# A change to a kernel

A Trainium2 kernel in raw Bass. Each change is traced through the code before it is run; then its result is given, and at the end why.

## The reference

~~~python
import numpy as np
import jax
import jax.numpy as jnp
def _softmax(x, axis=-1):
    return jax.nn.softmax(x, axis=axis)
def _gelu(x):
    return jax.nn.gelu(x, approximate=True)
def _silu(x):
    return jax.nn.silu(x)
def _sigmoid(x):
    return jax.nn.sigmoid(x)
def _layernorm(x, axis=-1, eps=1e-05):
    m = jnp.mean(x, axis=axis, keepdims=True)
    v = jnp.var(x, axis=axis, keepdims=True)
    return (x - m) / jnp.sqrt(v + eps)
def _scatter_add(tgt, idx, src, axis=0):
    return tgt.at[idx].add(src)
def _segment_sum(src, seg, n):
    return jax.ops.segment_sum(src, seg, n)
kernel_name = 'mk_conv_preact_d2_conv_nchw256_r4_98800e'
def setup_inputs(seed: int=0):
    np.random.seed(seed)
    _w = jnp.asarray
    def _rec_inputs():
        import jax
        import jax.numpy as jnp
        _gk = jax.random.key(seed)
        x = -8.268e-05 + 0.9999 * jax.random.normal(jax.random.fold_in(_gk, 1), (16, 64, 56, 56), jnp.float32)
        return x
    x = _rec_inputs()
    def _L0_conv_setup():
        import jax, jax.numpy as jnp
        import numpy as np
        B, C, H, W = (16, 64, 56, 56)
        HEADS, DH, WS = (16, 16, 7)
        EPS = 1e-06
        key = jax.random.key(seed)
        k1, k2, k3 = jax.random.split(key, 3)
        return {'x': jax.random.normal(k1, (B, C, H, W), jnp.float32), 'bn_gamma': jnp.ones((C,), jnp.float32), 'bn_beta': jnp.zeros((C,), jnp.float32), 'bn_mean': jnp.zeros((C,), jnp.float32), 'bn_var': jnp.ones((C,), jnp.float32), 'qk_w': jax.random.normal(k2, (2 * C, C), jnp.float32) * 0.02, 'v_w': jax.random.normal(k3, (C, C), jnp.float32) * 0.02}
    _L0_conv_all = _L0_conv_setup()
    _L0_conv_in = {k: v for k, v in _L0_conv_all.items() if k in ('bn_gamma', 'bn_beta', 'bn_mean', 'bn_var', 'qk_w', 'v_w')}
    del _L0_conv_all
    def _L1_conv_setup():
        import jax, jax.numpy as jnp
        import numpy as np
        KSIZE = 5
        PAD = 2
        DILATE = 1
        STRIDE = 1
        NHEADS = 8
        def extract_patches(x, ksize=KSIZE, pad=PAD, dilate=DILATE, stride=STRIDE):
            N, D, H, W = x.shape
            xp = jnp.pad(x, ((0, 0), (0, 0), (pad, pad), (pad, pad)))
            Ho = (H + 2 * pad - dilate * (ksize - 1) - 1) // stride + 1
            Wo = (W + 2 * pad - dilate * (ksize - 1) - 1) // stride + 1
            slices = []
            for i in range(ksize):
                for j in range(ksize):
                    r0, c0 = (i * dilate, j * dilate)
                    slices.append(xp[:, :, r0:r0 + (Ho - 1) * stride + 1:stride, c0:c0 + (Wo - 1) * stride + 1:stride])
            return jnp.stack(slices, axis=2)
        key = jax.random.key(seed)
        k1, k2 = jax.random.split(key)
        N, D, H, W = (8, 64, 56, 56)
        outC = 64
        x = jax.random.normal(k1, (N, D, H, W), dtype=jnp.float32)
        w_out = jax.random.normal(k2, (outC, D), dtype=jnp.float32) * (1.0 / np.sqrt(D))
        b_out = jnp.zeros((outC,), dtype=jnp.float32)
        return {'x': x, 'w_out': w_out, 'b_out': b_out}
    _L1_conv_all = _L1_conv_setup()
    _L1_conv_in = {k: v for k, v in _L1_conv_all.items() if k in ('w_out', 'b_out')}
    del _L1_conv_all
    return {'x': x, 'L0_conv_bn_gamma': _L0_conv_in['bn_gamma'], 'L0_conv_bn_beta': _L0_conv_in['bn_beta'], 'L0_conv_bn_mean': _L0_conv_in['bn_mean'], 'L0_conv_bn_var': _L0_conv_in['bn_var'], 'L0_conv_qk_w': _L0_conv_in['qk_w'], 'L0_conv_v_w': _L0_conv_in['v_w'], 'L1_conv_w_out': _L1_conv_in['w_out'], 'L1_conv_b_out': _L1_conv_in['b_out']}
def reference(x, L0_conv_bn_gamma, L0_conv_bn_beta, L0_conv_bn_mean, L0_conv_bn_var, L0_conv_qk_w, L0_conv_v_w, L1_conv_w_out, L1_conv_b_out):
    import jax
    import jax.numpy as jnp
    def _L0_conv_ref(x, bn_gamma, bn_beta, bn_mean, bn_var, qk_w, v_w):
        import jax, jax.numpy as jnp
        import numpy as np
        B, C, H, W = (16, 64, 56, 56)
        HEADS, DH, WS = (16, 16, 7)
        EPS = 1e-06
        Bb, Cc, Hh, Ww = x.shape
        scale = DH ** (-0.5)
        inv = bn_gamma / jnp.sqrt(bn_var + EPS)
        xn = (x - bn_mean[:, None, None]) * inv[:, None, None] + bn_beta[:, None, None]
        n1, n2 = (Hh // WS, Ww // WS)
        t = xn.reshape(Bb, Cc, WS, n1, WS, n2).transpose(0, 3, 5, 2, 4, 1)
        tok = t.reshape(Bb * n1 * n2, WS * WS, Cc)
        qk = (tok @ qk_w.T).reshape(-1, WS * WS, 2, HEADS, DH)
        q = qk[:, :, 0].transpose(0, 2, 1, 3)
        k = qk[:, :, 1].transpose(0, 2, 1, 3)
        attn = jax.nn.softmax(jnp.einsum('bhqd,bhkd->bhqk', q, k) * scale, axis=-1)
        v = jax.nn.relu(tok @ v_w.T).reshape(-1, WS * WS, HEADS, DH).transpose(0, 2, 1, 3)
        o = jnp.einsum('bhqk,bhkd->bhqd', attn, v)
        o = o.transpose(0, 2, 1, 3).reshape(Bb, n1, n2, WS, WS, Cc)
        out = o.transpose(0, 5, 3, 1, 4, 2).reshape(Bb, Cc, Hh, Ww)
        return out
    def _L1_conv_ref(x, w_out, b_out):
        import jax, jax.numpy as jnp
        import numpy as np
        KSIZE = 5
        PAD = 2
        DILATE = 1
        STRIDE = 1
        NHEADS = 8
        def extract_patches(x, ksize=KSIZE, pad=PAD, dilate=DILATE, stride=STRIDE):
            N, D, H, W = x.shape
            xp = jnp.pad(x, ((0, 0), (0, 0), (pad, pad), (pad, pad)))
            Ho = (H + 2 * pad - dilate * (ksize - 1) - 1) // stride + 1
            Wo = (W + 2 * pad - dilate * (ksize - 1) - 1) // stride + 1
            slices = []
            for i in range(ksize):
                for j in range(ksize):
                    r0, c0 = (i * dilate, j * dilate)
                    slices.append(xp[:, :, r0:r0 + (Ho - 1) * stride + 1:stride, c0:c0 + (Wo - 1) * stride + 1:stride])
            return jnp.stack(slices, axis=2)
        N, D, H, W = x.shape
        K2 = KSIZE * KSIZE
        hdim = D // NHEADS
        patches = extract_patches(x)
        p = patches.reshape(N, NHEADS, hdim, K2, H, W)
        q = x.reshape(N, NHEADS, hdim, 1, H, W)
        scores = (p * q).sum(axis=2, keepdims=True)
        att = jax.nn.softmax(scores, axis=3)
        out = (p * att).sum(axis=3).reshape(N, D, H, W)
        out = jnp.einsum('ndhw,od->nohw', out, w_out) + b_out[None, :, None, None]
        return out
    def _gn(v, G=32, eps=1e-05):
        B_, C_, H_, W_ = v.shape
        g = v.reshape(B_, G, C_ // G, H_, W_)
        m = jnp.mean(g, axis=(2, 3, 4), keepdims=True)
        s = jnp.var(g, axis=(2, 3, 4), keepdims=True)
        return ((g - m) / jnp.sqrt(s + eps)).reshape(v.shape)
    def _ln_c(v, eps=1e-06):
        m = jnp.mean(v, axis=1, keepdims=True)
        s = jnp.var(v, axis=1, keepdims=True)
        return (v - m) / jnp.sqrt(s + eps)
    def _ln_t(v, eps=1e-05):
        m = jnp.mean(v, axis=-1, keepdims=True)
        s = jnp.var(v, axis=-1, keepdims=True)
        return (v - m) / jnp.sqrt(s + eps)
    def _to_tokens(v):
        B_, C_, H_, W_ = v.shape
        return v.reshape(B_, C_, H_ * W_).transpose(0, 2, 1)
    def _from_tokens(t, like):
        B_, C_, H_, W_ = like.shape
        return t.transpose(0, 2, 1).reshape(B_, C_, H_, W_)
    x = x + _L0_conv_ref(_gn(x), L0_conv_bn_gamma, L0_conv_bn_beta, L0_conv_bn_mean, L0_conv_bn_var, L0_conv_qk_w, L0_conv_v_w)
    x = x + _L1_conv_ref(_gn(x), L1_conv_w_out, L1_conv_b_out)
    return x
_drawn_inputs = setup_inputs
def setup_inputs(seed=0):
    import zlib
    import numpy as np
    out = dict(_drawn_inputs(seed))
    spreads = {'L0_conv_bn_gamma': (1.0, 0.6),
     'L0_conv_bn_beta': (0.0, 0.8),
     'L0_conv_bn_mean': (0.0, 0.8),
     'L0_conv_bn_var': (1.0, 0.6),
     'L1_conv_b_out': (0.0, 0.1)}
    factors = {'L0_conv_qk_w': 8.0, 'L0_conv_v_w': 3.025}
    for name, (base, spread) in spreads.items():
        noise = np.random.default_rng([zlib.crc32(name.encode()), seed]).standard_normal(out[name].shape)
        drawn = base * np.exp(spread * noise) if base else spread * noise
        out[name] = jnp.asarray(drawn.astype(out[name].dtype))
    for name, factor in factors.items():
        out[name] = (out[name] * factor).astype(out[name].dtype)
    return out
~~~

## The kernel

This version passes the check below. Parts that the changes do not touch are left out, as marked.

~~~python
from contextlib import ExitStack
import concourse.bass as bass
from concourse import mybir
F32 = mybir.dt.float32
ALU = mybir.AluOpType
ACT = mybir.ActivationFunctionType
AX_X = mybir.AxisListType.X
P = 128
B, C, H, W = 16, 64, 56, 56
HW = H * W
BP = B // 2
BANK = 512
WS = 7
NI = H // WS
S = WS * WS
SP = 64
ELT = 4 * S
UT = 2 * ELT
HEADS_R = 8
HEADS_T = HEADS_R // 2
UNITS = BP * NI
VW = 48
ATT_SCALE = 16 ** -0.5
# ... lines 24 to 31 left out
KS = 5
R = 2
RG = 8
GR = H // RG
HR = GR + 2 * R
WP = W + 2 * R
HALO = HR * WP
RAW = HR * W
PIX = GR * W
LH = 8
# ... lines 42 to 86 stand in the diff
    order = []
# ... lines 88 to 104 stand in the diff
V_ORDER = [step for step in VECTOR_ORDER if step[0] == "value"]
RING_AT = {step: n for n, step in enumerate(RING_ORDER)}
V_AT = {step: n for n, step in enumerate(V_ORDER)}
LOADS = [("s", 0, 0), ("s", 0, 1), ("v", 0, 0), ("v", 0, 1), ("s", 1, 0), ("s", 1, 1)]
for j in range(LH - 1):
    LOADS += [("v", j + 1, 0)] + [("s", j + 2, a) for a in range(2) if j + 2 < LH] + [("v", j + 1, 1)]
# ... lines 111 to 118 stand in the diff
    earlier = [m for m in range(n) if RAW_SLOT[m] == RAW_SLOT[n]]
    return earlier[-1] if earlier else None
def merge_orders():
    TIMES = {"max": 4.6, "sub": 2.25, "reciprocal": 2.65}
    engine_of, time_of, needs, lag_of = {}, {}, {}, {}
    todo = {"dve": list(VECTOR_ORDER), "pool": list(POOL_ORDER), "pe": [], "act": []}
    def add(eng, step, time, after, lag=0.1):
        engine_of[step], time_of[step], needs[step], lag_of[step] = eng, time, [a for a in after if a], lag
        if eng in ("pe", "act"):
            todo[eng].append(step)
    def last_of(j, half):
        return [s for s in V_ORDER + RING_ORDER if s[:3] == ("value", j, half)]
    for n, step in enumerate(RING_ORDER):
        kind, j = step[:2]
        freed = ("sum", RING_ORDER[n - S_RING]) if n >= S_RING else None
        if kind == "score":
            rows, cols = shape_of(step[2])
            columns = GROUPS * rows * cols
            after = [freed, ("pixels", "s", j, step[3], GROUPS + 1)]
# ... lines 138 to 187 stand in the diff
            steps = last_of(j, half)
            for s in steps:
                earlier = None
                if s in RING_AT and RING_AT[s] > 0:
                    earlier = ("sum", RING_ORDER[RING_AT[s] - 1])
                elif s in V_AT and V_AT[s]:
                    earlier = ("sum", V_ORDER[V_AT[s] - 1])
                add("pe", ("sum", s), 1.0, [s, before, earlier])
    for n, (kind, j, a) in enumerate(LOADS):
        for piece in range(GROUPS + 2):
# ... lines 198 to 201 left out
            also = [s for s in RING_ORDER if s[:3] == ("value", j - 1, a)][-1:] if kind == "v" else []
            add("act", ("pixels", kind, j, a, piece), 0.9 if piece < GROUPS else 0.7,
                [free, ("pixels", kind, j, a, piece - 1) if piece else None,
                 ("pixels",) + LOADS[free_raw(n)] + (GROUPS - 1,) if free_raw(n) is not None else None] + also,
# ... lines 206 to 212 stand in the diff
            for step in (steps[:1] if eng in ("dve", "pool") else steps):
                if any(a not in end for a in needs[step]):
                    continue
                ready = max([end[a] for a in needs[step]], default=0.0) + lag_of[step]
# ... lines 217 to 219 left out
        (start, _, _), eng, step = best
        todo[eng].remove(step)
        free[eng] = end[step] = start + time_of[step]
        orders[eng].append(step)
    sync = [(end[("pixels",) + LOADS[free_raw(n)] + (GROUPS - 1,)], ("load", n)) for n in range(SLOTS_AT_FIRST, len(LOADS))]
# ... lines 225 to 239 stand in the diff
    attn_rows = attn_dram.rearrange("b2 c bp rg n -> (b2 c) bp (rg n)")
    with ExitStack() as ctx:
        def sem(name):
            return ctx.enter_context(nc.semaphore(name))
        consts = ctx.enter_context(nc.sbuf_tensor("consts", [P, 2400], F32))
        arena = ctx.enter_context(nc.sbuf_tensor("arena", [P, ROOM], F32))
        PS = ctx.enter_context(nc.psum_tensor("PS", [P, 8, BANK], F32))
# ... lines 247 to 251 left out
        def room(n):
            used[1] += n
            assert used[1] <= ROOM, used[1]
            return arena[:, used[1] - n:used[1]]
        ident = const(P)
# ... lines 257 to 277 left out
        no_rows = const(R * W)
        t_scale, t_bias, t_tmp = const(BP), const(BP), const(BP)
        fold = w_nat_all[:, PIX:PIX + GROUP]
        par_s = chunk_stats[:, 0:2 * 2 * LH * GROUPS].rearrange("p (n q g) -> p n q g", n=2, g=GROUPS)
        xs = room(BP * HW).rearrange("p (b n) -> p b n", b=BP)
# ... lines 283 to 294 left out
        raw = [room(CH * RAW) for _ in range(2)]
        xs_halves = room(2 * GROUPS * HALO).rearrange("p (a g h w) -> p a g h w", a=2, g=GROUPS, h=HR)
        sc = [room(NK * PIX).rearrange("p (k n) -> p k n", k=NK)]
        early_pairs = used[1] // HW
        ring = [room(TILE) for _ in range(S_RING)]
        xv = room(HD * HALO).rearrange("p (c h w) -> p c h w", c=HD, h=HR)
# ... lines 301 to 306 stand in the diff
        used[1] = 0
        x1_in = [room(HW) for _ in range(BP)]
        at_in = [room(HW) for _ in range(BP)]
        x_loaded = [sem(f"x_loaded{i}") for i in range(BP)]
# ... lines 311 to 340 left out
        added = sem("added")
        pair_ready = sem("pair_ready")
        sel_done = sem("sel_done")
        row_par_ready = sem("row_par_ready")
# ... lines 345 to 358 stand in the diff
        lsub_done = sem("lsub_done")
        lexp_done = sem("lexp_done")
        total_done = sem("total_done")
        lden_done = sem("lden_done")
# ... lines 363 to 369 left out
        o_stored = [sem(f"o_stored{half}") for half in range(2)]
# ... lines 371 to 376 left out
        def unit_pixels(u):
            off = (u // NI) * HW + (u % NI) * W
# ... lines 379 to 397 left out
        def await_ring_tile(eng, step):
            n = RING_AT[step]
            if n < 2 * S_TILES:
                eng.wait_ge(dve_score, n + 1)
            else:
                eng.wait_ge(pool_tile, n + 1 - 2 * S_TILES)
        def await_scores_made(eng, j, a):
            await_ring_tile(eng, ("score", j, S_TILES - 1, a))
        def await_half_made(eng, j, half):
            eng.wait_ge(v_made, 1 + max(n for n, step in enumerate(V_ORDER) if step[:3] == ("value", j, half)))
            if POOL_SHARE[j][half]:
                await_ring_tile(eng, ("value", j, half, POOL_SHARE[j][half][-1]))
        def await_half_summed(eng, j, half):
            eng.wait_ge(v_summed, 1 + max(n for n, step in enumerate(V_ORDER) if step[:3] == ("value", j, half)))
            if POOL_SHARE[j][half]:
                eng.wait_ge(ring_summed, 1 + RING_AT[("value", j, half, POOL_SHARE[j][half][-1])])
        def await_room_for_half(eng, j, half):
            if j:
                eng.wait_ge(o_stored[half], STORES * j)
# ... lines 417 to 428 stand in the diff
        def over_channels(weight):
            return weight.rearrange("p (h w) -> p h w", w=W).unsqueeze(1).to_broadcast([P, CH, GR, W])
        def by_channel(tile):
            return tile.rearrange("p (c h w) -> p c h w", c=CH, h=GR)
        @block.sync
        def _(sp):
            sp.dma_start(xs[:, 0, :], x_rows[:, 0, :]).then_inc(x_loaded[0], 16)
            sp.wait_ge(w_zeroed, 1)
            for b2 in range(2):
                rows = slice(b2 * C, (b2 + 1) * C)
                sp.dma_start(w_nat[b2][:, rows], qk_w).then_inc(par_loaded, 16)
                sp.dma_start(w_nat[2][rows, rows], v_w).then_inc(par_loaded, 16)
                sp.dma_start(w_nat[3][rows, rows], w_out).then_inc(par_loaded, 16)
                for n, v in enumerate((bn_gamma, bn_beta, bn_mean, bn_var, b_out)):
                    sp.dma_start(par[rows, n:n + 1], v.rearrange("(c o) -> c o", o=1)).then_inc(par_loaded, 16)
# ... lines 444 to 469 stand in the diff
                    sp.wait_ge(scaled[RAW_SLOT[n]], RAW_TURN[n])
                if LOADS[n][0] == "s":
                    for g in range(GROUPS):
                        load_for_scores(n, g)
                else:
                    load_for_values(n)
            def spread(j):
                sp.wait_ge(lden_done, j + 1)
                if j:
                    sp.wait_ge(out_scaled, 2 * j)
                for i in range(GROUPS):
                    for c in range(CH):
                        sp.dma_start(lden_of_rows[c * GROUP:(c + 1) * GROUP, i],
                                     lden[i * GROUP:(i + 1) * GROUP]).then_inc(lden_spread, 16)
            def store_half(j, half):
                if (j, half) == LATE:
                    sp.wait_ge(out_norm, 1)
                else:
# ... lines 488 to 515 stand in the diff
            def reload_x1(bp):
                sp.dma_start(x1_in[bp], x1_dram[:, bp, :]).then_inc(x1_reloaded[bp], 16)
            def reload_early():
                for a in range(2):
                    await_scores_made(sp, LH - 1, a)
                sp.wait_ge(total_done, LH - 1)
                sp.wait_ge(weight_placed, V_AT[V_ORDER[-1]] + 1 - sum(step[1] == LH - 1 for step in V_ORDER))
# ... lines 523 to 548 left out
        def _(pool):
# ... lines 550 to 599 left out
            def expand_keys(k, up):
                b2, e = k // 2, k % 2
# ... lines 602 to 616 left out
                        pool.wait_ge(s_done, 4 * u + k - 3)
                    expand_keys(k, up)
                    if k == 1 and not (isinstance(u, int) and u < 2):
                        add_residual(u - 2, up)
# ... lines 621 to 627 stand in the diff
                i = nc.gpsimd.memset(q[:, :, :, R + W:WP], 0.0)
            i.then_inc(pads_zeroed, 1)
            pool.wait_ge(pads_zeroed, 1)
            def room_in_ring(step):
                if RING_AT[step] >= S_RING:
                    pool.wait_ge(ring_summed, RING_AT[step] + 1 - S_RING)
            def score_product(step):
                _, j, t, a = step
# ... lines 636 to 638 left out
                tile, x_part, by = score_operands(step)
                nc.gpsimd.tensor_tensor(tile, x_part, by, ALU.mult).then_inc(pool_tile, 1)
            def value_product(step):
                _, j, half, k = step
                pool.wait_ge(xv_ready[half], j + 1)
# ... lines 644 to 651 stand in the diff
                nc.gpsimd.tensor_tensor(o_loc[half], o_loc[half], lden_of_rows, ALU.mult).then_inc(out_scaled, 1)
            for step in POOL_ORDER:
                if step[0] == "score":
                    score_product(step)
# ... lines 656 to 660 left out
        def _(act):
# ... lines 662 to 727 left out
            def normalise_pixels(kind, j, a, piece):
# ... lines 729 to 737 left out
                if piece < CH:
                    if kind == "s":
                        scale, bias = (par_s[:, m, 2 * j + a, piece:piece + 1] for m in range(2))
                    else:
                        chan = j * HD + a * CH + piece
                        scale, bias = (row_par[:, m * C + chan:m * C + chan + 1] for m in range(2))
                    i = nc.scalar.activation(dst[:, piece, :, R:R + W], buf[:, piece], ACT.Identity, bias=bias, scale=scale)
                    if piece == CH - 1:
                        i.then_inc(scaled[RAW_SLOT[n]], 1)
                    return
                end = piece - CH
                if end == 0:
                    act.wait_ge(scaled[RAW_SLOT[n]], RAW_TURN[n] + 1)
                h = (0, R + GR)[end]
                rows = dst[:, :, h:h + R, R:R + W]
# ... lines 753 to 780 stand in the diff
                v = sc[j % 2][:, m * KS:(m + 1) * KS, :].rearrange("p k n -> p (k n)")
                nc.scalar.activation(v, v, ACT.Exp).then_inc(lexp_done, 1)
            def place_weight(n):
                _, j, _, k = V_ORDER[n]
                if k % KS == 0 or n == 0 or V_ORDER[n - 1][2] != V_ORDER[n][2]:
                    act.wait_ge(lexp_done, SUB_PARTS * j + k // KS + 1)
                if n >= W_BANKS:
                    act.wait_ge(v_made, n + 1 - W_BANKS)
                nc.scalar.activation(PS[:, 2 + n % W_BANKS, 0:PIX], sc[j % 2][:, k, :], ACT.Copy).then_inc(weight_placed, 1)
            def evict_half(j, half):
                await_half_summed(act, j, half)
                await_room_for_half(act, j, half)
                nc.scalar.activation(o_loc[half], PS[:, 4:8, 0:PIX], ACT.Copy).then_inc(evicted, 1)
            for step in ORDERS["act"]:
                if step[0] == "pixels":
# ... lines 796 to 801 stand in the diff
                    place_weight(step[1])
                else:
                    evict_half(*step[1:])
        @block.vector
        def _(dve):
# ... lines 807 to 931 left out
            for g in range(GROUPS):
                for c in range(CH):
                    src = PS[g * GROUP:(g + 1) * GROUP, 2, 0:2 * C].rearrange("p (n q c) -> p n q c", n=2, c=CH)
# ... lines 935 to 938 left out
            def score_product(task):
                _, j, t, a = task
                if t == 0:
                    dve.wait_ge(xs_ready[a], 1)
                if RING_AT[task] >= S_RING:
                    dve.wait_ge(ring_summed, RING_AT[task] + 1 - S_RING)
                tile, x_part, by = score_operands(task)
# ... lines 946 to 952 stand in the diff
                                        AX_X, ALU.max).then_inc(lmax_done, 1)
            def subtract_part(j, m):
                if m == 0:
                    dve.wait_ge(lmax_done, MAX_PARTS * (j + 1))
# ... lines 957 to 959 left out
            def value_product(task):
                _, j, half, k = task
# ... lines 962 to 1001 left out
        def _(pe):
# ... lines 1003 to 1108 left out
            nc.tensor.transpose(PS[0:2 * BP, 1, 0:P], g_pair, ident).then_inc(sel_done, 1)
            pe.wait_ge(pair_ready, 2)
            for n in range(2):
                for b2 in range(2):
# ... lines 1113 to 1144 stand in the diff
                _, j, half, k = task
                if task in V_AT:
                    n = V_AT[task]
                    pe.wait_ge(v_made, n + 1)
                    tile = v_tiles[n % V_RING]
                else:
                    await_ring_tile(pe, task)
# ... lines 1152 to 1156 left out
                for i in range(GROUPS):
                    for c in range(CH):
                        src, dst = slice(i * GROUP, (i + 1) * GROUP), slice(c * GROUP, (c + 1) * GROUP)
                        mm = nc.tensor.matmul(PS[dst, 4 + i, 0:PIX], ident[src, src], tile[src, c * PIX:(c + 1) * PIX],
                                              start=done == 0, stop=done == NK - 1)
                mm.then_inc(v_summed if task in V_AT else ring_summed, 1)
            for step in ORDERS["pe"]:
                if step[0] == "total":
                    total(*step[1:])
# ... lines 1166 to 1173 stand in the diff
                    if bp:
                        pe.wait_ge(fin_ready, 2 * bp + g - 1)
                    for k in range(4 * g, 4 * g + 4):
                        i = nc.tensor.matmul(PS[:, k, 0:PIX], wout_T, at_in[bp][:, k * PIX:(k + 1) * PIX],
# ... lines 1178 to 1181 left out
def kernel(**inputs):
# ... lines 1183 to 1188 left out
    for name in _INS:
        a = _np.ascontiguousarray(inputs[name])
        arrays[f"in_{name}_dram"] = a
        args.append(nc.dram_tensor(f"in_{name}_dram", a.shape, _mybir.dt.from_np(a.dtype), kind="ExternalInput").ap())
    args.append(nc.dram_tensor("out_dram", (B, C, H, W), _mybir.dt.float32, kind="ExternalOutput").ap())
# ... lines 1194 to 1196 left out
~~~

## The check

Each version is built for the chip and then run in the instruction-level simulator with its race detector on. The run must end, and the outputs must be finite and agree with the reference within bounds. A version can fail by a data race, a semaphore race, a deadlock, NaN or inf, wrong values, a read of memory that it has not written, or a refusal by the build. The simulator fills memory that was never written with NaN and refuses most reads of bytes that still belong to an earlier tile.

## Change 1, to the kernel above

~~~diff
--- before.py
+++ after.py
@@ -42,45 +42,38 @@
 HD = C // LH
 NK = KS * KS
 CH = HD // 2
-TILE = CH * (GR + R) * (W + R)
-HALF_PLANE = [(0, 0), (0, 1), (0, 2)] + [(dy, dx) for dy in (1, 2) for dx in range(-2, 3)]
+TILE = CH * (GR + R) * W
+HALF_PLANE = [(dy, dx) for dy in (2, 1) for dx in range(-2, 3)] + [(0, 2), (0, 1), (0, 0)]
 ALL_SHIFTS = [(dy, dx) for dy in range(-2, 3) for dx in range(-2, 3)]
 def slot_of(dy, dx):
     return (dy + R) * KS + dx + R
-def region(dy, dx):
-    rows = GR + dy
-    c0 = min(R, R - dx)
-    return R - dy, rows, c0, W + abs(dx)
-def segments(rows, cols):
-    if rows * cols <= BANK:
-        return [(0, rows)]
-    half = (rows + 1) // 2
-    return [(0, half), (half, rows)]
+def mirrored_columns(dx):
+    return max(0, dx), max(0, -dx), W - abs(dx)
 S_TILES = len(HALF_PLANE)
-UNITS_OF = [(t, s) for t, (dy, dx) in enumerate(HALF_PLANE) for s in range(len(segments(*region(dy, dx)[1::2])))]
-S_UNITS = len(UNITS_OF)
 GROUPS = 4
 GROUP = P // GROUPS
-STORES = 16 * GROUPS * CH
+STORES = 16 * GROUPS
 ROOM = 50800
+LINE = R * W + BP * HW
 SPREADS = 16 * GROUPS * GROUPS
 MAX_PARTS, SUB_PARTS = 4, KS
 S_RING, V_RING = 3, 3
 W_BANKS = 2
-RECIPROCAL_AT = 47
+RECIPROCAL_AT = 5
 SCALE_AT = [1, 3]
-SHARE_AT = [9, 17]
-POOL_SHARE = [[range(0), range(0)]] * (LH - 1) + [[range(16, NK), range(16, NK)]]
+SHARE_AT = 10
+POOL_SHARE = [[(16, 17), (21, 22)]] * (LH - 1) + [[range(18, NK), range(15, NK)]]
 LATE = (LH - 1, 1)
 def shape_of(t):
-    _, rows, _, cols = region(*HALF_PLANE[t])
-    return rows, cols
+    return GR + HALF_PLANE[t][0], W
+def t_dy(t):
+    return HALF_PLANE[t][0]
 def vector_order():
     order = [("score", 0, t, a) for t in range(S_TILES) for a in range(2)]
     for j in range(LH):
         order += [("max", j, m) for m in range(MAX_PARTS)] + [("sub", j, m) for m in range(SUB_PARTS)]
         own = [("value", j, half, k) for half in range(2) for k in range(NK) if k not in POOL_SHARE[j][half]]
-        at = RECIPROCAL_AT * len(own) // (2 * NK)
+        at = len(own) - RECIPROCAL_AT
         order += own[:at] + [("reciprocal", j)] + own[at:]
     return order + [("norm",) + LATE]
 def pool_order():
@@ -88,17 +81,17 @@
     for j in range(1, LH + 1):
         own = [[("value", j - 1, half, k) for k in POOL_SHARE[j - 1][half]] for half in range(2)]
         if j == LH:
-            order += own[0][:2] + [("scale", j - 2, 0), ("scale", j - 2, 1)] + own[0][2:] + own[1] + [("scale", LH - 1, 0)]
+            order += [("scale", j - 2, 0), ("scale", j - 2, 1)] + own[0] + own[1] + [("scale", LH - 1, 0)]
             break
         for n, (t, a) in enumerate((t, a) for t in range(S_TILES) for a in range(2)):
             if j > 1 and n in SCALE_AT:
                 order.append(("scale", j - 2, SCALE_AT.index(n)))
             order.append(("score", j, t, a))
-            for half in range(2):
-                if n >= SHARE_AT[half] and (n - SHARE_AT[half]) % 2 == 0:
-                    order += own[half][:1]
-                    own[half] = own[half][1:]
-        assert not own[0] and not own[1]
+            if n >= SHARE_AT and (n - SHARE_AT) % 2 == 0:
+                order += own[0][:1]
+                own[0] = own[0][1:]
+        order += own[1]
+        assert not own[0]
     return order
 VECTOR_ORDER, POOL_ORDER = vector_order(), pool_order()
 RING_ORDER = VECTOR_ORDER[:2 * S_TILES] + [step for step in POOL_ORDER if step[0] != "scale"]
@@ -111,8 +104,7 @@
 SLOTS_AT_FIRST = 4
 RAW_SLOT = [n if n < SLOTS_AT_FIRST else n % 2 for n in range(len(LOADS))]
 RAW_TURN = [RAW_SLOT[:n].count(slot) for n, slot in enumerate(RAW_SLOT)]
-EARLY_DMAS = 2 * GROUPS * CH
-LOAD_DMAS = [EARLY_DMAS if n == 0 else GROUPS * CH if kind == "s" else 2 for n, (kind, _, _) in enumerate(LOADS)]
+LOAD_DMAS = [GROUPS if kind == "s" else 2 for kind, _, _ in LOADS]
 def loaded_by(n):
     return 16 * sum(LOAD_DMAS[m] for m in range(n + 1) if RAW_SLOT[m] == RAW_SLOT[n])
 def free_raw(n):
@@ -138,50 +130,43 @@
             if n < 2 * S_TILES:
                 add("dve", step, 0.15 + 1.04e-3 * columns, after)
             else:
-                add("pool", step, 0.25 + 1.95e-3 * columns, after)
+                add("pool", step, 0.15 + (1.7 if t_dy(step[2]) == 0 else 2.2 if HALF_PLANE[step[2]][1] == 0 else 1.82) * 1e-3 * columns, after)
         else:
-            add("pool", step, 3.3, [freed, ("pixels", "v", j, step[2], CH + 1), ("exp", j, step[3] // KS)])
+            add("pool", step, 3.0, [freed, ("pixels", "v", j, step[2], CH + 1), ("exp", j, step[3] // KS)])
     for n, step in enumerate(V_ORDER):
-        add("dve", step, 1.8, [("sum", V_ORDER[n - V_RING]) if n >= V_RING else None, ("weight", n),
+        add("dve", step, 1.76, [("sum", V_ORDER[n - V_RING]) if n >= V_RING else None, ("weight", n),
                                ("pixels", "v", step[1], step[2], CH + 1)])
-        add("act", ("weight", n), 0.52, [("exp", step[1], step[3] // KS), V_ORDER[n - W_BANKS] if n >= W_BANKS else None])
+        add("act", ("weight", n), 0.48, [("exp", step[1], step[3] // KS), V_ORDER[n - W_BANKS] if n >= W_BANKS else None])
     for j in range(LH):
         for m in range(MAX_PARTS):
-            add("dve", ("max", j, m), TIMES["max"], [("copy", j, S_UNITS - 1)])
+            add("dve", ("max", j, m), TIMES["max"], [("copy", j, S_TILES - 1)])
         for m in range(SUB_PARTS):
             add("dve", ("sub", j, m), TIMES["sub"], [("max", j, MAX_PARTS - 1)])
             add("act", ("exp", j, m), 1.85, [("sub", j, m)])
-        add("dve", ("reciprocal", j), TIMES["reciprocal"], [("total", j, NK - 1)])
+        add("dve", ("reciprocal", j), TIMES["reciprocal"], [("total", j, SUB_PARTS - 1)])
         for half in range(2):
             summed = [("sum", s) for s in last_of(j, half)]
             if (j, half) == LATE:
                 add("dve", ("norm", j, half), 1.85, summed + [("reciprocal", j)], 3.0)
                 continue
             add("act", ("evict", j, half), 1.6, summed + [("scale", j - 1, half) if j else None], 0.1)
-            add("pool", ("scale", j, half), 3.4, [("evict", j, half), ("reciprocal", j)], 5.0)
-        for k in range(NK):
-            add("pe", ("total", j, k), 0.72, [("exp", j, k // KS), ("sub", j, SUB_PARTS - 1), ("total", j, k - 1) if k else None])
-        for u, (t, s) in enumerate(UNITS_OF):
+            add("pool", ("scale", j, half), 3.0, [("evict", j, half), ("reciprocal", j)], 5.0)
+        for m in range(SUB_PARTS):
+            add("pe", ("total", j, m), 3.4, [("exp", j, m), ("sub", j, SUB_PARTS - 1), ("total", j, m - 1) if m else None])
+        cleared = [("total", j - 2, SUB_PARTS - 1)] if j >= 2 else [("pixels", "v", 0, 1, CH + 1)]
+        if j >= 2:
+            cleared += [("weight", n) for n, v in enumerate(V_ORDER) if v[1] == j - 2][-1:]
+            cleared += [s for s in RING_ORDER if s[:2] == ("value", j - 2)][-1:]
+        add("act", ("borders", j), 1.0, cleared)
+        for t in range(S_TILES):
             rows, cols = shape_of(t)
-            lo, hi = segments(rows, cols)[s]
-            last = s == len(segments(rows, cols)) - 1
-            before = ("copy", j, u - 1) if u else ("copy", j - 1, S_UNITS - 1) if j else None
+            before = ("copy", j, t - 1) if t else ("copy", j - 1, S_TILES - 1) if j else None
             for a in range(2):
-                made = ("score", j, t, a)
-                here = ("sum", made) if last else ("part", made)
-                n = RING_AT[made]
-                earlier = ("sum", RING_ORDER[n - 1]) if n and not (a == 1 and not last) else None
-                if last and a == 0:
-                    earlier = ("part", ("score", j, t, 1)) if s else earlier
-                if a == 1 and not last:
-                    earlier = ("part", ("score", j, t, 0))
-                add("pe", here, 0.3 + 1.67e-3 * (hi - lo) * cols, [made, before, earlier], 1.0 if j else 0.1)
-            ends = ("sum", ("score", j, t, 1)) if last else ("part", ("score", j, t, 1))
-            copies = 1 if t == 0 else 2
-            add("act", ("copy", j, u), copies * (0.2 + 0.83e-3 * min(PIX, (hi - lo) * W)),
-                [ends] + ([("weight", n) for n, v in enumerate(V_ORDER) if v[1] == j - 2][-1:] if j >= 2 else [])
-                + ([("total", j - 2, NK - 1)] if j >= 2 else [("pixels", "v", 0, 1, GROUPS + 1)])
-                + ([s for s in RING_ORDER if s[:2] == ("value", j - 2)][-1:] if j >= 2 else []), 0.6 if j else 0.1)
+                n = RING_AT[("score", j, t, a)]
+                add("pe", ("sum", ("score", j, t, a)), 0.2 + 1.67e-3 * rows * cols,
+                    [("score", j, t, a), before, ("sum", RING_ORDER[n - 1]) if n else None], 0.6 if j else 0.1)
+            add("act", ("copy", j, t), (1 if HALF_PLANE[t] == (0, 0) else 2) * 0.5,
+                [("sum", ("score", j, t, 1)), ("borders", j)], 0.4 if j else 0.1)
     for j in range(LH):
         for half in range(2):
             before = ("evict", j, 0) if half else ("evict", j - 1, 1) if j else None
@@ -206,7 +191,7 @@
                 0.3 + (10.0 if free_raw(n) is not None and not piece else 0.0))
     end, free = {}, {eng: 0.0 for eng in todo}
     orders = {eng: [] for eng in todo}
-    rank = {"weight": 0, "exp": 1, "evict": 1, "sum": 0, "part": 1, "copy": 2, "total": 3, "pixels": 4}
+    rank = {"weight": 0, "exp": 1, "evict": 1, "sum": 0, "copy": 2, "total": 3, "borders": 3, "pixels": 4}
     while any(todo.values()):
         best = None
         for eng, steps in todo.items():
@@ -225,15 +210,16 @@
     sync += [(end[("reciprocal", j)], ("spread", j)) for j in range(LH)]
     sync += [(end[("norm", j, half) if (j, half) == LATE else ("scale", j, half)], ("store", j, half))
              for j in range(LH) for half in range(2)]
-    sync.append((max(end[("score", LH - 1, S_TILES - 1, 1)], end[("total", LH - 2, NK - 1)],
+    sync.append((max(end[("score", LH - 1, S_TILES - 1, 1)], end[("total", LH - 2, SUB_PARTS - 1)],
                      end[("weight", V_AT[("value", LH - 1, 0, 0)] - 1)], end[("pixels",) + LOADS[-1] + (GROUPS - 1,)]),
                  ("reload",)))
     orders["sp"] = [step for _, step in sorted(sync)]
     return orders
 ORDERS = merge_orders()
 def build(nc, x, bn_gamma, bn_beta, bn_mean, bn_var, qk_w, v_w, w_out, b_out, out):
-    x1_flat = nc.dram_tensor("x1_dram", (1, 2 * C * BP * HW + 2 * R * W), F32).ap()
-    x1_dram = x1_flat[0:1, R * W:R * W + 2 * C * BP * HW].rearrange("o (p bp n) -> p (o bp) n", p=2 * C, bp=BP)
+    x1_flat = nc.dram_tensor("x1_dram", (1, 2 * C * LINE + R * W), F32).ap()
+    x1_lines = x1_flat[0:1, 0:2 * C * LINE].rearrange("o (p n) -> p (o n)", p=2 * C)
+    x1_dram = x1_lines[:, R * W:].rearrange("p (bp n) -> p bp n", bp=BP)
     attn_dram = nc.dram_tensor("attn_dram", (2, C, BP, RG, PIX), F32).ap()
     x_rows = x.rearrange("(bp b2) c h w -> (b2 c) bp (h w)", b2=2)
     out_rows = out.rearrange("(bp b2) c h w -> (b2 c) bp (h w)", b2=2)
@@ -301,6 +287,7 @@
         sc.append(room(NK * PIX).rearrange("p (k n) -> p k n", k=NK))
         raw += [sc[1].rearrange("p k n -> p (k n)")[:, n * CH * RAW:(n + 1) * CH * RAW] for n in range(2)]
         v_tiles = [room(CH * PIX) for _ in range(V_RING)]
+        room(2)
         lden_of_rows = room(GROUPS * PIX).rearrange("p (i n) -> p i n", i=GROUPS)
         o_loc = [room(CH * PIX).rearrange("p (c n) -> p c n", c=CH) for _ in range(2)]
         smax, lsum = PS[:, 1, 0:PIX], PS[:, 1, 0:PIX]
@@ -345,14 +332,13 @@
         no_rows_ready = sem("no_rows_ready")
         edges_stored = sem("edges_stored")
         pads_zeroed = sem("pads_zeroed")
-        x1_stored = sem("x1_stored")
+        x1_stored = [sem(f"x1_stored{late}") for late in range(2)]
         raw_loaded = [sem(f"raw_loaded{n}") for n in range(SLOTS_AT_FIRST)]
         scaled = [sem(f"scaled{n}") for n in range(SLOTS_AT_FIRST)]
         xs_ready = [sem(f"xs_ready{a}") for a in range(2)]
         xv_ready = [sem(f"xv_ready{a}") for a in range(2)]
         dve_score = sem("dve_score")
         pool_tile = sem("pool_tile")
-        part_summed = sem("part_summed")
         ring_summed = sem("ring_summed")
         sc_copied = sem("sc_copied")
         lmax_done = sem("lmax_done")
@@ -417,12 +403,13 @@
         def score_operands(step):
             _, j, t, a = step
             dy, dx = HALF_PLANE[t]
-            r0, rows, c0, cols = region(dy, dx)
+            r0, rows = R - dy, GR + dy
             X = xs_halves[:, a]
-            tile = ring[RING_AT[step] % S_RING][:, 0:GROUPS * rows * cols]
-            return (tile.rearrange("p (g h w) -> p g h w", g=GROUPS, h=rows),
-                    X[:, :, r0:r0 + rows, c0:c0 + cols],
-                    X[:, :, r0 + dy:r0 + dy + rows, c0 + dx:c0 + dx + cols])
+            tile = ring[RING_AT[step] % S_RING][:, 0:GROUPS * rows * W]
+            here, there = X[:, :, r0:r0 + rows, R:R + W], X[:, :, R:R + rows, R + dx:R + dx + W]
+            if dx == -1:
+                here, there = there, here
+            return tile.rearrange("p (g h w) -> p g h w", g=GROUPS, h=rows), here, there
         def shifted_values(half, k):
             dy, dx = ALL_SHIFTS[k]
             return xv[:, half * CH:(half + 1) * CH, R + dy:R + dy + GR, R + dx:R + dx + W]
@@ -444,26 +431,24 @@
             for bp in range(1, BP):
                 sp.dma_start(xs[:, bp, :], x_rows[:, bp, :]).then_inc(x_loaded[bp], 16)
             sp.wait_ge(no_rows_ready, 1)
-            sp.dma_start(x1_flat[0:1, 0:R * W], no_rows[0:1, :]).then_inc(edges_stored, 16)
-            sp.dma_start(x1_flat[0:1, R * W + 2 * C * BP * HW:], no_rows[0:1, :]).then_inc(edges_stored, 16)
+            sp.dma_start(x1_lines[:, 0:R * W], no_rows).then_inc(edges_stored, 16)
+            sp.dma_start(x1_flat[0:1, 2 * C * LINE:], no_rows[0:1, :]).then_inc(edges_stored, 16)
             def store_x1(bp):
                 sp.wait_ge(added, NI * (bp + 1))
-                sp.dma_start(x1_dram[:, bp, :], xs[:, bp, :]).then_inc(x1_stored, 16)
-            def load_for_scores(n, g, r0=0, r1=GROUP):
+                sp.dma_start(x1_dram[:, bp, :], xs[:, bp, :]).then_inc(x1_stored[bp > BP // 2], 16)
+            def load_for_scores(n, g):
                 _, j, a = LOADS[n]
-                for c in range(CH):
-                    off = ((g // 2 * C + j * HD + a * CH + c) * BP + BP // 2 * (g % 2)) * HW + r0 * PIX
-                    at = x1_flat[0:1, off:off + 1]
-                    src = bass.AP(at.tensor, at.offset, [[PIX, r1 - r0], [1, RAW]])
-                    sp.dma_start(raw[RAW_SLOT[n]][c * GROUP + r0:c * GROUP + r1, g * RAW:(g + 1) * RAW],
-                                 src).then_inc(raw_loaded[RAW_SLOT[n]], 16)
+                off = (g // 2 * C + j * HD + a * CH) * LINE + BP // 2 * (g % 2) * HW
+                at = x1_flat[0:1, off:off + 1]
+                src = bass.AP(at.tensor, at.offset, [[LINE, CH], [PIX, GROUP], [1, RAW]])
+                sp.dma_start(raw[RAW_SLOT[n]][:, g * RAW:(g + 1) * RAW], src).then_inc(raw_loaded[RAW_SLOT[n]], 16)
             def load_for_values(n):
                 _, j, a = LOADS[n]
                 buf = raw[RAW_SLOT[n]].rearrange("p (c n) -> p c n", c=CH)
                 for b2 in range(2):
-                    off = (b2 * C + j * HD + a * CH) * BP * HW
+                    off = (b2 * C + j * HD + a * CH) * LINE
                     at = x1_flat[0:1, off:off + 1]
-                    src = bass.AP(at.tensor, at.offset, [[PIX, C], [BP * HW, CH], [1, RAW]])
+                    src = bass.AP(at.tensor, at.offset, [[PIX, C], [LINE, CH], [1, RAW]])
                     sp.dma_start(buf[b2 * C:(b2 + 1) * C], src).then_inc(raw_loaded[RAW_SLOT[n]], 16)
             def load(n):
                 if n >= SLOTS_AT_FIRST:
@@ -488,28 +473,22 @@
                     sp.wait_ge(out_scaled, 2 * j + half + 1)
                 for i in range(GROUPS):
                     b2, first = i * GROUP // C, i * GROUP % C
-                    for c in range(CH):
-                        dst = attn_dram[b2, j * HD + half * CH + c].rearrange("bp rg n -> (bp rg) n")
-                        sp.dma_start(dst[first:first + GROUP], o_loc[half][c * GROUP:(c + 1) * GROUP, i]).then_inc(o_stored[half], 16)
-            for bp in range(BP - 1):
+                    dst = attn_dram[b2, j * HD + half * CH:j * HD + half * CH + CH].rearrange("c bp rg n -> c (bp rg) n")
+                    sp.dma_start(dst[:, first:first + GROUP], o_loc[half][:, i]).then_inc(o_stored[half], 16)
+            for bp in range(BP // 2 + 1):
                 store_x1(bp)
             sp.wait_ge(edges_stored, 32)
-            sp.wait_ge(x1_stored, 16 * (BP - 1))
+            sp.wait_ge(x1_stored[0], 16 * (BP // 2 + 1))
             sp.wait_ge(x1_stats, 2 * NI)
-            missing = [(BP - 1) * RG % GROUP - 1 if g % 2 else 0 for g in range(GROUPS)]
-            for g in range(GROUPS):
-                if g % 2:
-                    load_for_scores(0, g, 0, missing[g])
-                else:
-                    load_for_scores(0, g, 1, GROUP)
-            store_x1(BP - 1)
-            sp.wait_ge(x1_stored, 16 * BP)
-            for g in range(GROUPS):
-                if g % 2:
-                    load_for_scores(0, g, missing[g], GROUP)
-                else:
-                    load_for_scores(0, g, 0, 1)
-            load(1)
+            for n in range(2):
+                for g in range(0, GROUPS, 2):
+                    load_for_scores(n, g)
+            for bp in range(BP // 2 + 1, BP):
+                store_x1(bp)
+            sp.wait_ge(x1_stored[1], 16 * (BP // 2 - 1))
+            for n in range(2):
+                for g in range(1, GROUPS, 2):
+                    load_for_scores(n, g)
             sp.wait_ge(x1_stats, UNITS)
             for n in range(2, SLOTS_AT_FIRST):
                 load(n)
@@ -621,7 +600,8 @@
             units(pool, unit, peel=2)
             add_residual(UNITS - 2, 0)
             add_residual(UNITS - 1, 1)
-            pool.wait_ge(x1_stored, 16 * BP)
+            pool.wait_ge(x1_stored[0], 16 * (BP // 2 + 1))
+            pool.wait_ge(x1_stored[1], 16 * (BP // 2 - 1))
             pool.wait_ge(x1_stats, UNITS)
             for q in (xs_halves.rearrange("p a g h w -> p (a g) h w"), xv):
                 nc.gpsimd.memset(q[:, :, :, 0:R], 0.0)
@@ -644,8 +624,10 @@
                 pool.wait_ge(lexp_done, SUB_PARTS * j + k // KS + 1)
                 room_in_ring(step)
                 tile = by_channel(ring[RING_AT[step] % S_RING][:, 0:CH * PIX])
-                nc.gpsimd.tensor_tensor(tile, shifted_values(half, k), over_channels(sc[j % 2][:, k, :]),
-                                        ALU.mult).then_inc(pool_tile, 1)
+                by = shifted_values(half, k), over_channels(sc[j % 2][:, k, :])
+                if ALL_SHIFTS[k][1] == -1:
+                    by = by[::-1]
+                nc.gpsimd.tensor_tensor(tile, *by, ALU.mult).then_inc(pool_tile, 1)
             def scale_half(j, half):
                 pool.wait_ge(evicted, 2 * j + half + 1)
                 pool.wait_ge(lden_spread, SPREADS * (j + 1))
@@ -753,28 +735,29 @@
                 i = nc.scalar.activation(rows, rows, ACT.Copy, scale=edge[:, end:end + 1])
                 if end == 1:
                     i.then_inc((xs_ready if kind == "s" else xv_ready)[a], 1)
-            def copy_scores(j, u):
-                t, s = UNITS_OF[u]
-                dy, dx = HALF_PLANE[t]
-                r0, rows, c0, cols = region(dy, dx)
-                segs = segments(rows, cols)
-                if s == len(segs) - 1:
-                    act.wait_ge(ring_summed, RING_AT[("score", j, t, 1)] + 1)
-                else:
-                    act.wait_ge(part_summed, j * (S_UNITS - S_TILES) + u - t + 1)
-                if u == 0 and j >= 2:
+            def clear_borders(j):
+                if j >= 2:
                     act.wait_ge(total_done, j - 1)
                     for half in range(2):
                         if POOL_SHARE[j - 2][half]:
                             await_ring_tile(act, ("value", j - 2, half, POOL_SHARE[j - 2][half][-1]))
-                a, b = segs[s]
-                src = PS[:, 0, 0:(b - a) * cols].rearrange("p (h w) -> p h w", w=cols)
-                for sy, sx, py, px in {(dy, dx, 0, 0), (-dy, -dx, -dy, -dx)}:
-                    top, left = R + py - r0, R + px - c0
-                    dst = sc[j % 2][:, slot_of(sy, sx), :].rearrange("p (h w) -> p h w", w=W)
-                    lo, hi = max(a, top), min(b, top + GR)
-                    if lo < hi:
-                        i = nc.scalar.activation(dst[:, lo - top:hi - top], src[:, lo - a:hi - a, left:left + W], ACT.Copy)
+                for dx in (-2, -1, 1, 2):
+                    slots = sorted(slot_of(-dy, -dx) for dy, x in HALF_PLANE if x == dx)
+                    n, width = len(slots), abs(dx)
+                    first = 0 if dx > 0 else W - width
+                    maps = sc[j % 2][:, slots[0]:slots[-1] + 1:KS].rearrange("p n (h w) -> p n h w", w=W)
+                    nc.scalar.activation(maps[:, :, :, first:first + width],
+                                         no_rows[:, 0:n * GR * width].rearrange("p (n h w) -> p n h w", n=n, h=GR), ACT.Copy)
+            def copy_scores(j, t):
+                dy, dx = HALF_PLANE[t]
+                act.wait_ge(ring_summed, RING_AT[("score", j, t, 1)] + 1)
+                src = PS[:, 0, 0:(GR + dy) * W].rearrange("p (h w) -> p h w", w=W)
+                dst = sc[j % 2][:, slot_of(dy, dx), :].rearrange("p (h w) -> p h w", w=W)
+                i = nc.scalar.activation(dst, src[:, dy:dy + GR], ACT.Copy)
+                if (dy, dx) != (0, 0):
+                    to, at, width = mirrored_columns(dx)
+                    dst = sc[j % 2][:, slot_of(-dy, -dx), :].rearrange("p (h w) -> p h w", w=W)
+                    i = nc.scalar.activation(dst[:, :, to:to + width], src[:, 0:GR, at:at + width], ACT.Copy)
                 i.then_inc(sc_copied, 1)
             def exponentials_of_part(j, m):
                 act.wait_ge(lsub_done, SUB_PARTS * j + m + 1)
@@ -796,6 +779,8 @@
                     normalise_pixels(*step[1:])
                 elif step[0] == "copy":
                     copy_scores(*step[1:])
+                elif step[0] == "borders":
+                    clear_borders(step[1])
                 elif step[0] == "exp":
                     exponentials_of_part(*step[1:])
                 elif step[0] == "weight":
@@ -946,7 +931,7 @@
                 nc.vector.tensor_tensor(tile, x_part, by, ALU.mult).then_inc(dve_score, 1)
             def max_part(j, m):
                 if m == 0:
-                    dve.wait_ge(sc_copied, S_UNITS * (j + 1))
+                    dve.wait_ge(sc_copied, S_TILES * (j + 1))
                 w = PIX // MAX_PARTS
                 nc.vector.tensor_reduce(smax[:, m * w:(m + 1) * w],
                                         sc[j % 2][:, :, m * w:(m + 1) * w].rearrange("p k n -> p n k"),
@@ -1113,32 +1098,24 @@
                     i = nc.tensor.matmul(PS[b2 * C:(b2 + 1) * C, 2, n * C:(n + 1) * C], row_sel[0:2 * BP, n * C:(n + 1) * C],
                                          pair_T[0:2 * BP, b2 * C:(b2 + 1) * C], start=True, stop=True)
             i.then_inc(sel_done, 1)
-            def sum_scores(task, segment):
+            def sum_scores(task):
                 _, j, t, a = task
+                if a == 0 and (j or t):
+                    pe.wait_ge(sc_copied, j * S_TILES + t)
+                await_ring_tile(pe, task)
                 rows, cols = shape_of(t)
-                u = UNITS_OF.index((t, segment))
-                lo, hi = segments(rows, cols)[segment]
-                last = segment == len(segments(rows, cols)) - 1
-                if a == 0 and (j or u):
-                    pe.wait_ge(sc_copied, j * S_UNITS + u)
-                if segment == 0:
-                    await_ring_tile(pe, task)
                 tile = ring[RING_AT[task] % S_RING]
                 for g in range(GROUPS):
-                    mm = nc.tensor.matmul(PS[g * GROUP:(g + 1) * GROUP, 0, 0:(hi - lo) * cols], fold,
-                                          tile[:, (g * rows + lo) * cols:(g * rows + hi) * cols],
-                                          start=a == 0, stop=a == 1)
-                if last:
-                    mm.then_inc(ring_summed, 1)
-                elif a == 1:
-                    mm.then_inc(part_summed, 1)
-            def total(j, k):
-                if k == 0:
+                    mm = nc.tensor.matmul(PS[g * GROUP:(g + 1) * GROUP, 0, 0:rows * cols], fold,
+                                          tile[:, g * rows * cols:(g + 1) * rows * cols], start=a == 0, stop=a == 1)
+                mm.then_inc(ring_summed, 1)
+            def total(j, m):
+                if m == 0:
                     pe.wait_ge(lsub_done, SUB_PARTS * (j + 1))
-                if k % KS == 0:
-                    pe.wait_ge(lexp_done, SUB_PARTS * j + k // KS + 1)
-                mm = nc.tensor.matmul(lsum, ident, sc[j % 2][:, k, :], start=k == 0, stop=k == NK - 1)
-                if k == NK - 1:
+                pe.wait_ge(lexp_done, SUB_PARTS * j + m + 1)
+                for k in range(m * KS, (m + 1) * KS):
+                    mm = nc.tensor.matmul(lsum, ident, sc[j % 2][:, k, :], start=k == 0, stop=k == NK - 1)
+                if m == SUB_PARTS - 1:
                     mm.then_inc(total_done, 1)
             summed = {}
             def sum_values(task):
@@ -1166,8 +1143,7 @@
                 elif step[1][0] == "value":
                     sum_values(step[1])
                 else:
-                    t = step[1][2]
-                    sum_scores(step[1], len(segments(*shape_of(t))) - 1 if step[0] == "sum" else 0)
+                    sum_scores(step[1])
             for bp in range(BP):
                 pe.wait_ge(attn_loaded[bp], 16)
                 for g in range(2):
~~~

### Trace

1. Hunks in order.
 - Constants: `TILE` 2016, new `HALF_PLANE` order, segments removed, `LINE`, `STORES`, `POOL_SHARE`, `RECIPROCAL_AT`.
 - `pool_order`: half-1 value products come after all scores of the next j.
 - `LOAD_DMAS`; the `merge_orders` dependencies ("borders" added, "part" removed, "total" per m).
 - DRAM layout `x1_lines`, `x1_dram`.
 - `room(2)`; `x1_stored` becomes two semaphores; `part_summed` removed.
 - `score_operands`: W columns, operand swap at dx = -1.
 - SP: edges, `store_x1`, `load_for_scores`, `load_for_values`, `store_half`, first loads.
 - Pool waits and value operand swap.
 - ACT: `clear_borders`, `copy_scores`. DVE: `sc_copied` count. PE: `sum_scores`, `total`.

2. Constants. HD = 8, CH = 4, GR = 7, HR = 11, RAW = 616, PIX = 392. A score tile has 4 x 9 x 56 = 2016 columns, exactly `TILE`. A ring value tile takes 1568, which fits. For one PSUM bank, 9 x 56 = 504 <= 512.

3. Space, in fp32 columns: raw 4928, xs_halves 5280, sc[0] 9800, giving 20008; ring 6048, xv 5280, sc[1] 9800, v_tiles 4704, 2, lden_of_rows 1568, o_loc 3136. The sum is 50546, against `ROOM = 50800`. `early_pairs` is 20008 // 3136 = 6, as before. It fits.

4. Do 56 columns give all 25 maps? Product (dy,dx) at p is x(p)·x(p+d), with row 0 at R-dy. The direct map takes `src[:, dy:dy + GR]`, all columns. The mirror at p is the product at p-d: rows 0..6, column w-dx. For dx = 2, `mirrored_columns` gives to 2, at 0, width 54; for dx = -2, to 0, at 2, width 54. The missing columns, 0..1 or 54..55, have p-d in the zeroed column pads, so the true score is 0.

5. `clear_borders`. For dx = 2 the slots are 0, 5, 10, first 0, width 2. For dx = -2, slots 4, 9, first 54. For dx = 1, slots 1, 6, 11; for dx = -1, slots 3, 8, first 55. These are exactly the gaps. It reads at most 3 x 7 x 2 = 42 of the 112 columns of `no_rows`, on all partitions. Thirteen direct plus twelve mirrored maps fill 25 slots.

6. Who writes `no_rows`? The writer is left out. Formerly only row 0 was read; now 128 rows are read by SP and ACT. `const(R * W)` allocates it and `no_rows_ready` gates SP. ACT reaches borders only after pixels whose loads follow that SP wait. Whether the fill covers every partition is not printed; this remains a small risk.

7. Do borders overwrite live sc? For j = 0, 1 they follow `("pixels", "v", 0, 1, CH + 1)`, by which point raw slots 2 and 3 inside sc[1] were read; the edge pieces wait `scaled[RAW_SLOT[n]]`. For j >= 2 ACT waits `total_done` j-1 and both pool shares through `await_ring_tile`; the last weight of j-2 precedes on ACT itself, whose queue the Trainium skill's PSUM page calls strict FIFO. That last weight reads slot 24 and borders write slots 0..11, so no bytes are shared there. Closed.

8. Score counts. `sc_copied` rises once per t, 13 per j. PE waits 13j+t: at j=0,t=1 it needs 1; at j=3,t=0 it needs 39; at j=7,t=12 it needs 103. DVE waits 13(j+1), last 104. Each bank-0 group is a=0 `start`, a=1 `stop`, over four distinct quadrants. No other printed score-loop matmul writes bank 0 in between. Closed.

9. `total`: five calls of five matmuls, start at k=0, stop at k=24, `total_done` at m=4. It waits all subtractions of j, so `smax` in the same bank 1 is finished with. Reciprocal j-1 precedes max j on DVE. Closed.

10. x1 layout. LINE = 112 + 25088 = 25200. Line p starts with two zero rows; its tail pad is line p+1's head, and the last has its own 112 words. An even group's last row starts at 31 x 392 = 12152 and ends at 12768, which is two rows into bp 4, so bp 0..4 suffice: `16 * (BP // 2 + 1)` = 80 on x1_stored[0]. Odd groups read from bp 3's last rows through bp 7 plus the next pad: x1_stored[1] gets 3 DMAs, wait 48. Both edge DMAs give 32. Counts agree.

11. First loads overwrite arena 0..4928, which lies in xs of bp 0 and 1 provided both layouts begin at offset 0 (the reset is left out). `x1_stats >= 2 * NI` = 16 covers those two, and both were stored. `LOAD_DMAS` is 4 for n = 0, 1: two even plus two odd groups. Matches.

12. New DMA shapes. `load_for_scores` writes `[128, 616]` from `[4, 32, 616]`; the store writes `[4, 32, 392]` from `o_loc[half][:, i]`, `[128, 392]`. Element counts and order agree: partition c·32+row. The SBUF side has its partitions in dim 0, so the DMA page's warning about later dims stepping partitions is not met. Whether the builder insists on equal ranks, the Trainium skill does not say. The store gives 4 DMAs of 16, which is `STORES = 64`.

13. Deadlock in the new pool order? For j: 26 scores, with values (j-1,0,16) and (j-1,0,17) after n = 10 and 12, then (j-1,1,21) and (j-1,1,22). Half-1 sums need evict(j-1,0), which needs scale(j-2,0), earlier at n = 1. Scale(j-2,1) at n = 3 needs evict(j-2,1), whose pool products were emitted before scores j. The final block puts both scales of j=6 first, then 7 + 10 products, then scale(7,0). No cycle. Each half still totals 23 + 2 = 25 sums, or 18 + 7 and 15 + 10 at j=7.

14. Reciprocal: position 41 of 46. Spread(j) waits out_scaled 2j, the scales of j-1 in scores j+1; the loads of s(j+1) precede v(j,1) in `LOADS`, and v(j,1) is needed by DVE before that reciprocal, so SP cannot hold them behind spread(j). Closed.

15. Reload hazard: is sc[0] slot 21 still read by pool value (6,1,21), now after the j=7 scores, when x1_in[5] (15680..18816) lands? Slot 21 spans 18440..18832, so they overlap. The printed waits (scores of j=7, `total_done`, `weight_placed`) do not cover that product.

16. Continuing 15: x1_in[0] and [1] also overwrite raw[0] and raw[1], whose last users are loads (v,7,0) and (v,7,1). Their pixels carry `also`, the last ring value of (6, a), in the model, and xv half 1 may only be rewritten after those products (`await_half_made` exists for that). The reload step is sorted after `LOADS[-1]`, so a wait on `scaled` would order the read transitively. That wait falls in left-out lines that the change did not need to touch. It is not a finding on printed lines.

17. Operand swaps at dx = -1 multiply the same elements; GpSimd touches only SBUF. `there` reaches row R+GR+dy <= 11 and column R+dx+W <= 60, inside xs_halves.

18. Weighing: no certain fault. The riskiest access is the early reload over slot 21, closed by the xv and raw reuse chain in step 16 only as far as unseen lines allow; next are the unequal DMA ranks and the unseen fill of `no_rows`. Forecast: the version is expected to pass, a data race at the reload being the most likely failure.

Verdict before the run: it passes the check (chance of passing: 73 in 100).

### Result

The version passed the check. It also gave the right result on a Trainium2 chip.

## Why change 1 passed

A near version produced NaN or inf:

~~~text
NonfiniteError: x1_dram has 336 nan elements, 0.4261363636363636%
~~~

From that version to this one:

~~~diff
--- before.py
+++ after.py
@@ -55,4 +55,5 @@
 STORES = 16 * GROUPS
 ROOM = 50800
+LINE = R * W + BP * HW
 SPREADS = 16 * GROUPS * GROUPS
 MAX_PARTS, SUB_PARTS = 4, KS
@@ -217,6 +218,7 @@
 ORDERS = merge_orders()
 def build(nc, x, bn_gamma, bn_beta, bn_mean, bn_var, qk_w, v_w, w_out, b_out, out):
-    x1_flat = nc.dram_tensor("x1_dram", (1, 2 * C * BP * HW + 2 * R * W), F32).ap()
-    x1_dram = x1_flat[0:1, R * W:R * W + 2 * C * BP * HW].rearrange("o (p bp n) -> p (o bp) n", p=2 * C, bp=BP)
+    x1_flat = nc.dram_tensor("x1_dram", (1, 2 * C * LINE + R * W), F32).ap()
+    x1_lines = x1_flat[0:1, 0:2 * C * LINE].rearrange("o (p n) -> p (o n)", p=2 * C)
+    x1_dram = x1_lines[:, R * W:].rearrange("p (bp n) -> p bp n", bp=BP)
     attn_dram = nc.dram_tensor("attn_dram", (2, C, BP, RG, PIX), F32).ap()
     x_rows = x.rearrange("(bp b2) c h w -> (b2 c) bp (h w)", b2=2)
@@ -430,6 +432,6 @@
                 sp.dma_start(xs[:, bp, :], x_rows[:, bp, :]).then_inc(x_loaded[bp], 16)
             sp.wait_ge(no_rows_ready, 1)
-            sp.dma_start(x1_flat[0:1, 0:R * W], no_rows[0:1, :]).then_inc(edges_stored, 16)
-            sp.dma_start(x1_flat[0:1, R * W + 2 * C * BP * HW:], no_rows[0:1, :]).then_inc(edges_stored, 16)
+            sp.dma_start(x1_lines[:, 0:R * W], no_rows).then_inc(edges_stored, 16)
+            sp.dma_start(x1_flat[0:1, 2 * C * LINE:], no_rows[0:1, :]).then_inc(edges_stored, 16)
             def store_x1(bp):
                 sp.wait_ge(added, NI * (bp + 1))
@@ -437,7 +439,7 @@
             def load_for_scores(n, g):
                 _, j, a = LOADS[n]
-                off = ((g // 2 * C + j * HD + a * CH) * BP + BP // 2 * (g % 2)) * HW
+                off = (g // 2 * C + j * HD + a * CH) * LINE + BP // 2 * (g % 2) * HW
                 at = x1_flat[0:1, off:off + 1]
-                src = bass.AP(at.tensor, at.offset, [[BP * HW, CH], [PIX, GROUP], [1, RAW]])
+                src = bass.AP(at.tensor, at.offset, [[LINE, CH], [PIX, GROUP], [1, RAW]])
                 sp.dma_start(raw[RAW_SLOT[n]][:, g * RAW:(g + 1) * RAW], src).then_inc(raw_loaded[RAW_SLOT[n]], 16)
             def load_for_values(n):
@@ -445,7 +447,7 @@
                 buf = raw[RAW_SLOT[n]].rearrange("p (c n) -> p c n", c=CH)
                 for b2 in range(2):
-                    off = (b2 * C + j * HD + a * CH) * BP * HW
+                    off = (b2 * C + j * HD + a * CH) * LINE
                     at = x1_flat[0:1, off:off + 1]
-                    src = bass.AP(at.tensor, at.offset, [[PIX, C], [BP * HW, CH], [1, RAW]])
+                    src = bass.AP(at.tensor, at.offset, [[PIX, C], [LINE, CH], [1, RAW]])
                     sp.dma_start(buf[b2 * C:(b2 + 1) * C], src).then_inc(raw_loaded[RAW_SLOT[n]], 16)
             def load(n):
~~~

It could most easily have broken in the early loads: `load_for_scores(n, g)` for even groups is issued after `store_x1(bp)` for bp 0 to 4 only. Row 0 of each channel's halo starts 112 elements before that channel's first pixel. In the near version the lines abut (`[[BP * HW, CH], [PIX, GROUP], [1, RAW]]`), so those 112 are the previous channel's last two rows of bp 7, not yet stored.

The message fits: 336 / 0.4261363636363636% = 78848 = 4 x 32 x 616, one load. 336 = 3 x 112: likely n = 0, g = 0, where channel 0's head is the zeroed pad and channels 1 to 3 meet unwritten rows.

Now `LINE = R * W + BP * HW` gives each line its own head, and `sp.dma_start(x1_lines[:, 0:R * W], no_rows)` fills all 128 under `sp.wait_ge(edges_stored, 32)`. An even group then ends at 12768, two rows into bp 4.

The earlier passing kernel had abutting lines too; `load_for_scores(0, g, 1, GROUP)` skipped row 0 until bp 7 was stored.

The rule that unwritten memory is NaN comes from the check. The later `scale=edge[:, end:end + 1]` is no excuse for reading those rows: NaN times zero stays NaN. The near version on a chip: not run.

The trace in hindsight. The forecast was right. Step 10 decided it: "Line p starts with two zero rows", and "bp 0..4 suffice" with 80, 48 and 32 as waits; it did not name the previous channel's tail as the danger.



Steps 6, 11 and 16 rested on left-out lines. The run settles the doubts: `no_rows` is written wherever it is read, the builder takes the `[4, 32, 616]` source against `[128, 616]`, and no race appeared at the reload. Step 15's overlap recounts correctly (slot 21 at 18440..18832, `x1_in[5]` at 15680..18816); the version holds that overlap, but no fault showed, and the ordering line is not printed. The last step ranked this above the early loads, where the near version failed.

To carry over. When loads are issued before all of a DRAM buffer is stored, count the halo of each line's first and last row against the stores waited for, including the part that falls into a neighbouring line. Check that a separate pad is written for every line.
